# Three relational graph layers, then a residual add and layer normalization

A Trainium2 kernel in raw Bass, and a series of changes to it. Each change is traced through the code, then its result is given.

The vector engine turns the edge list into a plan: for each of 49 windows of 128 destination nodes, the range of edge chunks that reach it. For each layer the tensor engine multiplies every node tile by the root matrix and the eight relation matrices, and the relation products are stored to a DRAM table. The scalar engine names table rows, gpsimd gathers them into 32 slots of `gath`, the vector engine builds one-hot matrices in `hot`, and the tensor engine sums their products into `acc` in PSUM bank 0, one window after another. The vector engine adds root product and bias and applies the ReLU; in the last layer a sigmoid, the residual and the normalization replace the ReLU. Semaphores alone order the engines, among them `slots_free`, `arrived`, `hot_ready`, `acc_ready`, `h_ready` and `y_stored`.

## The reference

~~~python
import numpy as np
import jax
import jax.numpy as jnp
def _softmax(x, axis=-1):
    return jax.nn.softmax(x, axis=axis)
def _gelu(x):
    return jax.nn.gelu(x, approximate=True)
def _silu(x):
    return jax.nn.silu(x)
def _sigmoid(x):
    return jax.nn.sigmoid(x)
def _layernorm(x, axis=-1, eps=1e-05):
    m = jnp.mean(x, axis=axis, keepdims=True)
    v = jnp.var(x, axis=axis, keepdims=True)
    return (x - m) / jnp.sqrt(v + eps)
def _scatter_add(tgt, idx, src, axis=0):
    return tgt.at[idx].add(src)
def _segment_sum(src, seg, n):
    return jax.ops.segment_sum(src, seg, n)
kernel_name = 'mk_gnn_resnorm_d1_gnn_r8_704003'
def setup_inputs(seed: int=0):
    np.random.seed(seed)
    _w = jnp.asarray
    def _rec_inputs():
        import jax
        import jax.numpy as jnp
        _gk = jax.random.key(seed)
        x = -0.0003713 + 1 * jax.random.normal(jax.random.fold_in(_gk, 1), (6250, 256), jnp.float32)
        src = jax.random.randint(jax.random.fold_in(_gk, 2), (200000,), 0, 6250, jnp.int32)
        dst = jnp.minimum((6250 * jax.random.uniform(jax.random.fold_in(_gk, 3), (200000,)) ** 2.0).astype(jnp.int32), 49999)
        _o = jnp.argsort(dst, stable=True)
        src = src[_o]
        dst = dst[_o]
        edge_type_8 = jax.random.randint(jax.random.fold_in(_gk, 12), (200000,), 0, 8, jnp.int32)
        return (x, src, dst, edge_type_8)
    x, src, dst, edge_type_8 = _rec_inputs()
    def _L0_gnn_setup():
        import jax, jax.numpy as jnp
        import numpy as np
        N_NODES = 6250
        N_EDGES = 37500
        N_REL = 8
        D = 256
        N_LAYERS = 3
        def _rgcn_layer(x, W, root, bias, src, dst, seg):
            agg = jax.ops.segment_sum(x[src], seg, num_segments=N_REL * N_NODES)
            agg = agg.reshape(N_REL, N_NODES, -1)
            return jnp.einsum('rnd,rde->ne', agg, W) + x @ root + bias
        key = jax.random.key(seed)
        k1, k2, k3, k4, k5 = jax.random.split(key, 5)
        x = jax.random.normal(k1, (N_NODES, D), dtype=jnp.float32)
        scale = 1.0 / np.sqrt(D)
        weights = jax.random.normal(k2, (N_LAYERS, N_REL, D, D), dtype=jnp.float32) * scale
        roots = jax.random.normal(k3, (N_LAYERS, D, D), dtype=jnp.float32) * scale
        biases = jnp.zeros((N_LAYERS, D), dtype=jnp.float32)
        edge_index = jax.random.randint(k4, (2, N_EDGES), 0, N_NODES, dtype=jnp.int64)
        edge_type = jax.random.randint(k5, (N_EDGES,), 0, N_REL, dtype=jnp.int64)
        return {'x': x, 'weights': weights, 'roots': roots, 'biases': biases, 'edge_index': edge_index, 'edge_type': edge_type}
    _L0_gnn_all = _L0_gnn_setup()
    _L0_gnn_in = {k: v for k, v in _L0_gnn_all.items() if k in ('weights', 'roots', 'biases')}
    del _L0_gnn_all
    return {'x': x, 'src': src, 'dst': dst, 'edge_type_8': edge_type_8, 'L0_gnn_weights': _L0_gnn_in['weights'], 'L0_gnn_roots': _L0_gnn_in['roots'], 'L0_gnn_biases': _L0_gnn_in['biases']}
def reference(x, src, dst, edge_type_8, L0_gnn_weights, L0_gnn_roots, L0_gnn_biases):
    import jax
    import jax.numpy as jnp
    def _L0_gnn_ref(x, weights, roots, biases, edge_index, edge_type):
        import jax, jax.numpy as jnp
        import numpy as np
        N_NODES = 6250
        N_EDGES = 37500
        N_REL = 8
        D = 256
        N_LAYERS = 3
        def _rgcn_layer(x, W, root, bias, src, dst, seg):
            agg = jax.ops.segment_sum(x[src], seg, num_segments=N_REL * N_NODES)
            agg = agg.reshape(N_REL, N_NODES, -1)
            return jnp.einsum('rnd,rde->ne', agg, W) + x @ root + bias
        src, dst = (edge_index[0], edge_index[1])
        seg = edge_type * N_NODES + dst
        h = x
        for l in range(N_LAYERS - 1):
            h = jax.nn.relu(_rgcn_layer(h, weights[l], roots[l], biases[l], src, dst, seg))
        h = jax.nn.sigmoid(_rgcn_layer(h, weights[-1], roots[-1], biases[-1], src, dst, seg))
        return h
    edge_index = jnp.stack([src, dst])
    x = _layernorm(x + _L0_gnn_ref(x, L0_gnn_weights, L0_gnn_roots, L0_gnn_biases, edge_index, edge_type_8), axis=-1)
    return x
_drawn_inputs = setup_inputs
def setup_inputs(seed=0):
    import zlib
    import numpy as np
    out = dict(_drawn_inputs(seed))
    spreads = {'L0_gnn_biases': (0.0, 0.1)}
    factors = {}
    for name, (base, spread) in spreads.items():
        noise = np.random.default_rng([zlib.crc32(name.encode()), seed]).standard_normal(out[name].shape)
        drawn = base * np.exp(spread * noise) if base else spread * noise
        out[name] = jnp.asarray(drawn.astype(out[name].dtype))
    for name, factor in factors.items():
        out[name] = (out[name] * factor).astype(out[name].dtype)
    return out
~~~

## The kernel

This version passes the check below.

~~~python
import concourse.bass as bass
from concourse import mybir
from contextlib import ExitStack
F32 = mybir.dt.float32
I32 = mybir.dt.int32
ALU = mybir.AluOpType
ACT = mybir.ActivationFunctionType
AXX = mybir.AxisListType.X
ds = bass.ds
P = 128
SLOTS = 32
PAIRS = SLOTS // 2
LOG_PAIRS = PAIRS.bit_length() - 1
PLAN = 8
COLS = 512
NO_NODE = float(1 << 20)
FAR = 2048.0
def relational_graph_layers(nc, x, src, dst, edge_type, weights, roots, biases, out):
    N, D = x.shape
    E = src.shape[0]
    L, R = weights.shape[0], weights.shape[1]
    T = -(-N // P)
    LAST = N - (T - 1) * P
    C = -(-E // P)
    CB = -(-(C + SLOTS + 7) // P)
    CP = CB * P
    FULL = E // P
    FB = FULL // P
    KD = D // P
    RD = R * D
    YG = RD // COLS
    HG = YG // 2
    EPS = 1e-5
    ctx = ExitStack()
    with ctx:
        def sb(name, shape, dt=F32):
            return ctx.enter_context(nc.sbuf_tensor(name, shape, dt))
        def sem(name):
            return ctx.enter_context(nc.semaphore(name))
        ytab = [nc.dram_tensor(f"ytab{i}", (T * P, RD), F32).ap() for i in range(2)]
        yrow = [y.rearrange("n (r e) -> (n r) e", e=D) for y in ytab]
        w_sb = sb("w_sb", [P, L, KD, RD])
        root_sb = sb("root_sb", [P, L, KD, D])
        bias_sb = sb("bias_sb", [1, L * D])
        hroot = sb("hroot", [P, T, D])
        rows_t = sb("rows_t", [P, CP], I32)
        dst_t = sb("dst_t", [P, CP])
        node_no = sb("node_no", [P, T * P])
        ident = sb("ident", [P, P])
        ones = sb("ones", [P, P])
        nought = sb("nought", [1, D], mybir.dt.bfloat16)
        bias_all = sb("bias_all", [P, L, D])
        eps = sb("eps", [P, 1])
        plan = sb("plan", [1, (T + 1) * PLAN], I32)
        gath = sb("gath", [P, SLOTS, D])
        gath_flat = gath[:, :, :].rearrange("p s d -> p (s d)")
        rowslot = sb("rowslot", [P, SLOTS], I32)
        hot = sb("hot", [P, 4, P])
        xin = sb("xin", [P, 2, D])
        h_sb = sb("h_sb", [P, D])
        s_sb = sb("s_sb", [P, D])
        h_t = sb("h_t", [P, 2, KD, P])
        ystage = sb("ystage", [P, RD])
        stats = sb("stats", [P, 6])
        mv = sb("mv", [P, 2])
        std = sb("std", [P, 1])
        rstd = sb("rstd", [P, 1])
        z_sb = sb("z_sb", [P, D])
        o_sb = sb("o_sb", [P, D])
        late = w_sb[:, 1:3, :, :].rearrange("p l k n -> p (l k n)")
        rows_f = late[:, 0:CP]
        dst_f = late[:, CP:2 * CP]
        dst_v = late[:, 2 * CP:3 * CP]
        spread_hi = dst_v
        reach_lo = rows_f
        reach = dst_f
        spread = late[:, 3 * CP:4 * CP]
        chunk_no = gath_flat[:, 0:CP]
        src_r, typ_r, dst_r = (gath_flat[:, i * CP:(i + 1) * CP].bitcast(I32) for i in range(1, 4))
        part_no = sb("part_no", [P, 1])
        lo = sb("lo", [P, 1])
        hi = sb("hi", [P, 1])
        dlow = sb("dlow", [P, CB])
        dhigh = sb("dhigh", [P, CB])
        tri = sb("tri", [P, P])
        shift = sb("shift", [P, P])
        v = {name: sb(name, [P, 1]) for name in (
            "last_1", "from_end", "first_far", "first", "last", "is_window", "is_last", "first_quad",
            "last_quad", "quads", "same", "many", "share", "end", "end_up", "start", "twice")}
        vi = {name: sb(name, [P, 1], I32) for name in ("i0", "i1", "i2", "i3", "i4", "i5")}
        part_1 = sb("part_1", [P, 1])
        next_quad = sb("next_quad", [P, 1])
        counts = sb("counts", [P, 2])
        plan_c = sb("plan_c", [P, PLAN], I32)
        bank = [ctx.enter_context(nc.psum_tensor(f"bank{i}", [P, COLS], F32)) for i in range(8)]
        acc = bank[0]
        ps_t = [bank[1], bank[7]]
        ps_r = bank[2]
        ps_y = bank[3:3 + YG]
        consts_pool = sem("consts_pool")
        pads = sem("pads")
        edges_in = sem("edges_in")
        w0_in = sem("w0_in")
        late_in = sem("late_in")
        dve_step = sem("dve_step")
        edge_rows = sem("edge_rows")
        tr_ready = sem("tr_ready")
        tr_taken = sem("tr_taken")
        spread_ready = sem("spread_ready")
        span_ready = sem("span_ready")
        span_taken = sem("span_taken")
        steps_ready = sem("steps_ready")
        sum_ready = sem("sum_ready")
        plan_ready = sem("plan_ready")
        plan_in = sem("plan_in")
        x_in = [sem(f"x_in{i}") for i in range(2)]
        xt_done = sem("xt_done")
        ht_copied = sem("ht_copied")
        r_ready = sem("r_ready")
        r_taken = sem("r_taken")
        y_ready = sem("y_ready")
        y_taken = sem("y_taken")
        y_stored = [sem(f"y_stored{i}") for i in range(2)]
        slots_free = sem("slots_free")
        rows_ready = sem("rows_ready")
        gathered = [sem(f"gathered{i}") for i in range(SLOTS)]
        arrived = sem("arrived")
        hot_ready = sem("hot_ready")
        acc_ready = sem("acc_ready")
        acc_taken = sem("acc_taken")
        sig_done = sem("sig_done")
        res_in = sem("res_in")
        stats_done = sem("stats_done")
        std_done = sem("std_done")
        o_ready = sem("o_ready")
        norm_step = sem("norm_step")
        z_ready = sem("z_ready")
        h_ready = sem("h_ready")
        sum_done = sem("sum_done")
        bias_ready = sem("bias_ready")
        bias_taken = sem("bias_taken")
        res_done = sem("res_done")
        bn_done = sem("bn_done")
        o_stored = sem("o_stored")
        block = ctx.enter_context(nc.Block())
        def edge_view(a):
            return a[0:FB * P * P].rearrange("(b p e) -> p b e", p=P, e=P)
        MOST = T * CP // 2
        def planned(eng, t, k, least=0, most=MOST):
            return eng.value_load(plan[0:1, ds(t * PLAN + k, 1)], min_val=least, max_val=most)
        def window(eng, t):
            return planned(eng, t, 0), planned(eng, t, 1, 2), planned(eng, t, 2, 0, C // 2), planned(eng, t, 3)
        def totals(eng):
            end = planned(eng, T, 1, PAIRS)
            return end, end + planned(eng, T, 3)
        def column(c, n=1):
            return ds(nc.s_assert_within(c, 0, CP - n, skip_runtime_bounds_check_because=(
                "a window's steps end at most SLOTS + 6 chunks past its last chunk")), n)
        @block.sync
        def _(sp):
            sp.wait_ge(pads, 1)
            for raw, given in ((src_r, src), (typ_r, edge_type), (dst_r, dst)):
                sp.dma_start(raw[:, 0:FB * P].rearrange("p (b e) -> p b e", e=P),
                             edge_view(given)).then_inc(edges_in, 16)
                sp.dma_start(raw[0:FULL - FB * P, FB * P:(FB + 1) * P],
                             given[FB * P * P:FULL * P].rearrange("(p e) -> p e", e=P)).then_inc(edges_in, 16)
                sp.dma_start(raw[FULL - FB * P:FULL - FB * P + 1, FB * P:FB * P + E - FULL * P],
                             given[FULL * P:E].rearrange("(p e) -> p e", p=1)).then_inc(edges_in, 16)
            sp.dma_start(xin[:, 0, :], x[0:P, :]).then_inc(x_in[0], 16)
            sp.dma_start(w_sb[:, 0, :, :].rearrange("p k (r e) -> p k r e", e=D)[:, 0],
                         weights[0, :, 0:P, :].rearrange("r k e -> k r e")).then_inc(w0_in, 16)
            sp.dma_start(w_sb[:, 0, :, :].rearrange("p k (r e) -> p k r e", e=D)[:, 1],
                         weights[0, :, P:D, :].rearrange("r k e -> k r e")).then_inc(w0_in, 16)
            for l in range(L):
                sp.dma_start(root_sb[:, l, :, :], roots[l].rearrange("(k p) e -> p k e", p=P)).then_inc(w0_in, 16)
            sp.dma_start(bias_sb[:, :], biases.rearrange("(a l) e -> a (l e)", a=1)).then_inc(w0_in, 16)
            sp.dma_start(xin[:, 1, :], x[P:2 * P, :]).then_inc(x_in[1], 16)
            with sp.Fori(2, T - 2, 2) as t:
                for i in range(2):
                    sp.wait_ge(xt_done, t + i - 1)
                    sp.dma_start(xin[:, i, :], x[ds((t + i) * P, P), :]).then_inc(x_in[i], 16)
            sp.wait_ge(xt_done, T - 2)
            sp.dma_start(xin[0:LAST, 0, :], x[(T - 1) * P:N, :]).then_inc(x_in[0], 16)
            sp.wait_ge(plan_ready, 1)
            sp.dma_start(plan[0:1, :].rearrange("a (t k) -> a t k", k=PLAN), plan_c[0:T + 1, :]).then_inc(plan_in, 16)
            for l in range(1, L):
                for k in range(KD):
                    sp.dma_start(w_sb[:, l, k, :].rearrange("p (r e) -> p r e", e=D),
                                 weights[l, :, k * P:(k + 1) * P, :].rearrange("r k e -> k r e")).then_inc(late_in, 16)
            sp.wait_ge(plan_in, 16)
            total, _ = totals(sp)
            for l in range(L):
                with sp.Fori(0, total, PAIRS) as s:
                    landed = sp.snap((total * l + s) * (16 // PAIRS) + 16)
                    for i in range(SLOTS):
                        sp.wait_ge(gathered[i], landed)
                        if i % 2:
                            sp.sem_inc(arrived, 1)
        @block.gpsimd
        def _(pool):
            pool.iota(part_no[:, :], [[0, 1]], base=0, channel_multiplier=1,
                      allow_small_or_imprecise_dtypes=True).then_inc(consts_pool, 1)
            pool.iota(node_no[:, :], [[1, T * P]], base=0, channel_multiplier=0,
                      allow_small_or_imprecise_dtypes=True).then_inc(consts_pool, 1)
            pool.iota(chunk_no, [[1, CP]], base=1, channel_multiplier=0,
                      allow_small_or_imprecise_dtypes=True).then_inc(consts_pool, 1)
            pool.wait_ge(plan_in, 16)
            total, _ = totals(pool)
            for l in range(L):
                pool.wait_ge(y_stored[0], 16 * T * (l + 1))
                pool.wait_ge(y_stored[1], 16 * T * (l + 1))
                with pool.Fori(0, total, PAIRS) as s:
                    quads = pool.snap((total * l + s) >> 1)
                    for i in range(SLOTS):
                        if i % 4 == 0:
                            pool.wait_ge(rows_ready, quads + (i // 4 + 1))
                            pool.nop(nofuse=True)
                        pool.indirect_dma_start(
                            out=gath[:, i, :], out_offset=None, in_=yrow[l % 2],
                            in_offset=bass.IndirectOffsetOnAxis(ap=rowslot[:, i:i + 1], axis=0),
                        ).then_inc(gathered[i], 16)
        @block.scalar
        def _(act):
            def h_t_copy(n, i, again=True):
                act.wait_ge(xt_done, n + 1)
                if again:
                    act.wait_ge(y_ready, (n - 1) * YG)
                nc.scalar.copy(h_t[:, i, :, :].rearrange("p k m -> p (k m)"),
                               ps_t[i][:, 0:D]).then_inc(ht_copied, 1)
            def y_take(n, again=True):
                act.wait_ge(r_ready, n + 1)
                nc.scalar.copy(hroot[:, ds(n, 1), :], ps_r[:, 0:D]).then_inc(r_taken, 1)
                for half in range(2):
                    if again:
                        act.wait_ge(y_stored[half], n * 16)
                    for k in range(half * HG, (half + 1) * HG):
                        act.wait_ge(y_ready, n * YG + (k + 1))
                        nc.scalar.copy(ystage[:, k * COLS:(k + 1) * COLS], ps_y[k][:, :]).then_inc(y_taken, 1)
                    y_store(n, n, half, ytab[0])
            def y_store(n, t, half, table):
                act.wait_ge(y_taken, n * YG + (half + 1) * HG)
                w = HG * COLS
                act.dma_start(table[ds(t * P, P), half * w:(half + 1) * w],
                              ystage[:, half * w:(half + 1) * w]).then_inc(y_stored[half], 16)
            h_t_copy(0, 0, False)
            h_t_copy(1, 1, False)
            y_take(0, False)
            with act.Fori(1, T - 3, 2) as t:
                h_t_copy(t + 1, 0)
                y_take(t)
                h_t_copy(t + 2, 1)
                y_take(t + 1)
            h_t_copy(T - 1, 0)
            for t in (T - 2, T - 1):
                y_take(t)
            act.wait_ge(plan_in, 16)
            _, steps = totals(act)
            def name_rows(l, t):
                first, end, chunk, twice = window(act, t)
                new = planned(act, t, 4)
                used = act.snap(steps * l + twice + 2)
                with act.Fori(new, end, 2) as g:
                    act.wait_ge(slots_free, g + used)
                    nc.scalar.copy(rowslot[:, ds((g & (PAIRS - 2)) * 2, 4)],
                                   rows_t[:, column((chunk + (g - first)) * 2, 4)]).then_inc(rows_ready, 1)
            for l in range(L - 1):
                def store_both(t):
                    for half in range(2):
                        y_store((l + 1) * T + t, t, half, ytab[(l + 1) % 2])
                name_rows(l, 0)
                name_rows(l, 1)
                with act.Fori(2, T) as t:
                    name_rows(l, t)
                    store_both(t - 2)
                store_both(T - 2)
                store_both(T - 1)
            def last_steps(t):
                def at(lag):
                    return not isinstance(t, int) or 0 <= t - lag < T
                if at(1):
                    rows = LAST if isinstance(t, int) and t - 1 == T - 1 else P
                    if not isinstance(t, int) or t >= 2:
                        act.wait_ge(stats_done, t - 1)
                    act.dma_start(xin[0:rows, 0, :], x[ds((t - 1) * P, rows), :]).then_inc(res_in, 16)
                    act.wait_ge(sum_done, t)
                    nc.scalar.activation(hroot[:, ds(t - 1, 1), :], hroot[:, ds(t - 1, 1), :],
                                         ACT.Sigmoid).then_inc(sig_done, 1)
                if at(2):
                    act.wait_ge(stats_done, t - 1)
                    nc.scalar.activation(std[:, :], mv[:, 1:2], ACT.Sqrt, bias=eps[:, 0:1]).then_inc(std_done, 1)
                if at(3):
                    rows = LAST if isinstance(t, int) and t - 3 == T - 1 else P
                    act.wait_ge(o_ready, t - 2)
                    act.dma_start(out[ds((t - 3) * P, rows), :], o_sb[0:rows, :]).then_inc(o_stored, 16)
            for t in range(4):
                name_rows(L - 1, t)
                last_steps(t)
            with act.Fori(4, T) as t:
                name_rows(L - 1, t)
                last_steps(t)
            for t in range(T, T + 3):
                last_steps(t)
            act.wait_ge(o_stored, 16 * T)
        @block.vector
        def _(dve):
            chain = [0]
            def link(made):
                chain[0] += 1
                made.then_inc(dve_step, 1)
                dve.wait_ge(dve_step, chain[0])
            V = nc.vector
            V.memset(src_r[:, FB * P:CP], 0)
            V.memset(typ_r[:, FB * P:CP], 0)
            V.memset(rowslot[:, :], 0)
            V.memset(ones[:, :], 1.0)
            V.memset(nought[:, :], 0.0)
            V.memset(plan_c[:, :], 0)
            V.memset(eps[:, :], EPS)
            link(V.memset(dst_r[:, FB * P:CP], int(NO_NODE)))
            dve.sem_inc(pads, 1)
            dve.wait_ge(consts_pool, 3)
            V.tensor_scalar(ident[:, :], node_no[:, 0:P], part_no[:, 0:1], None, ALU.is_equal)
            V.tensor_scalar(tri[:, :], node_no[:, 0:P], part_no[:, 0:1], None, ALU.is_ge)
            V.tensor_scalar(lo[:, :], part_no[:, :], float(P), None, ALU.mult)
            V.tensor_scalar(hi[:, :], part_no[:, :], float(P), float(P), ALU.mult, ALU.add)
            V.tensor_scalar(v["is_window"][:, :], part_no[:, :], float(T), None, ALU.is_lt)
            V.tensor_scalar(v["is_last"][:, :], part_no[:, :], float(T - 1), None, ALU.is_ge)
            link(V.tensor_scalar(part_1[:, :], part_no[:, :], 1.0, None, ALU.add))
            V.tensor_scalar(shift[:, :], node_no[:, 0:P], part_1[:, 0:1], None, ALU.is_equal)
            dve.wait_ge(edges_in, 9 * 16)
            V.scalar_tensor_tensor(rows_f, src_r[:, :], float(R), typ_r[:, :], ALU.mult, ALU.add)
            link(V.tensor_copy(dst_f, dst_r[:, :]))
            dve.sem_inc(edge_rows, 1)
            link(V.scalar_tensor_tensor(dst_v, dst_f, NO_NODE / 2, dst_f, ALU.is_lt, ALU.mult))
            by_chunk = "p (b e) -> p b e"
            V.tensor_reduce(dlow[:, :], dst_f.rearrange(by_chunk, e=P), AXX, ALU.min)
            link(V.tensor_reduce(dhigh[:, :], dst_v.rearrange(by_chunk, e=P), AXX, ALU.max))
            for end, made in ((dlow, spread), (dhigh, spread_hi)):
                V.tensor_tensor(made.rearrange(by_chunk, e=P), ident[:, :].unsqueeze(1).broadcast_to([P, CB, P]),
                                end[:, :].unsqueeze(2).broadcast_to([P, CB, P]), ALU.mult).then_inc(spread_ready, 1)
            for i, to in enumerate((rows_t, dst_t)):
                for b in range(4):
                    dve.wait_ge(tr_ready, 4 * i + b + 1)
                    w = min(COLS, CP - b * COLS)
                    V.tensor_copy(to[:, b * COLS:b * COLS + w], bank[4 * i + b][:, 0:w]).then_inc(tr_taken, 1)
            for b in range(4):
                dve.wait_ge(span_ready, b + 1)
                w = min(COLS, CP - b * COLS)
                V.tensor_scalar(reach_lo[:, b * COLS:b * COLS + w], bank[b][:, 0:w], hi[:, 0:1], None,
                                ALU.is_lt).then_inc(span_taken, 1)
            dve.wait_ge(span_taken, 4)
            for b in range(4):
                dve.wait_ge(span_ready, b + 5)
                w = min(COLS, CP - b * COLS)
                V.scalar_tensor_tensor(reach[:, b * COLS:b * COLS + w], bank[4 + b][:, 0:w], lo[:, 0:1],
                                       reach_lo[:, b * COLS:b * COLS + w], ALU.is_ge, ALU.mult).then_inc(span_taken, 1)
            dve.wait_ge(span_taken, 8)
            link(V.tensor_tensor(reach_lo, reach, chunk_no, ALU.mult))
            link(V.tensor_reduce(v["last_1"][:, :], reach_lo, AXX, ALU.max))
            link(V.tensor_scalar(spread, chunk_no, -1.0, FAR + 1, ALU.mult, ALU.add))
            link(V.tensor_tensor(reach_lo, reach, spread, ALU.mult))
            link(V.tensor_reduce(v["from_end"][:, :], reach_lo, AXX, ALU.max))
            link(V.tensor_scalar(v["first_far"][:, :], v["from_end"][:, :], -1.0, FAR, ALU.mult, ALU.add))
            link(V.tensor_scalar(v["first"][:, :], v["first_far"][:, :], float(C - 1), None, ALU.min))
            link(V.scalar_tensor_tensor(v["last"][:, :], v["last_1"][:, :], -1.0, v["first"][:, :], ALU.add, ALU.max))
            V.tensor_copy(vi["i0"][:, :], v["first"][:, :])
            link(V.tensor_copy(vi["i1"][:, :], v["last"][:, :]))
            V.tensor_scalar(vi["i2"][:, :], vi["i0"][:, :], 2, None, ALU.arith_shift_right)
            link(V.tensor_scalar(vi["i3"][:, :], vi["i1"][:, :], 2, None, ALU.arith_shift_right))
            V.tensor_copy(v["end"][:, :], vi["i3"][:, :])
            link(V.tensor_copy(v["first_quad"][:, :], vi["i2"][:, :]))
            link(V.scalar_tensor_tensor(v["last_quad"][:, :], v["first_quad"][:, :], 1.0, v["end"][:, :], ALU.add, ALU.max))
            link(V.tensor_scalar(next_quad[:, :], v["last_quad"][:, :], 1.0, None, ALU.add))
            dve.sem_inc(steps_ready, 1)
            link(V.tensor_tensor(v["many"][:, :], next_quad[:, :], v["first_quad"][:, :], ALU.subtract))
            link(V.tensor_tensor(v["quads"][:, :], v["many"][:, :], v["is_window"][:, :], ALU.mult))
            dve.wait_ge(sum_ready, 1)
            link(V.scalar_tensor_tensor(v["same"][:, :], v["first_quad"][:, :], 1.0, acc[:, 0:1], ALU.add, ALU.is_equal))
            link(V.scalar_tensor_tensor(counts[:, 1:2], v["quads"][:, :], 2.0, v["same"][:, :], ALU.is_ge, ALU.mult))
            link(V.tensor_tensor(counts[:, 0:1], v["quads"][:, :], counts[:, 1:2], ALU.subtract))
            dve.sem_inc(steps_ready, 1)
            dve.wait_ge(sum_ready, 2)
            V.tensor_scalar(v["end"][:, :], acc[:, 2:3], 2.0, None, ALU.mult)
            V.tensor_scalar(plan_c[:, 3:4], acc[:, 3:4], 2.0, None, ALU.mult)
            V.tensor_scalar(v["twice"][:, :], counts[:, 0:1], 2.0, None, ALU.mult)
            link(V.tensor_scalar(v["share"][:, :], counts[:, 1:2], 2.0, None, ALU.mult))
            link(V.tensor_tensor(v["start"][:, :], v["end"][:, :], v["twice"][:, :], ALU.subtract))
            V.tensor_copy(plan_c[:, 4:5], v["start"][:, :])
            V.tensor_tensor(plan_c[:, 0:1], v["start"][:, :], v["share"][:, :], ALU.subtract)
            V.tensor_scalar(plan_c[:, 2:3], v["first_quad"][:, :], 2.0, None, ALU.mult)
            link(V.tensor_scalar(vi["i4"][:, :], v["end"][:, :], float(PAIRS - 1), None, ALU.add))
            link(V.tensor_scalar(vi["i5"][:, :], vi["i4"][:, :], LOG_PAIRS, LOG_PAIRS, ALU.arith_shift_right, ALU.arith_shift_left))
            link(V.tensor_tensor(v["end_up"][:, :], vi["i5"][:, :], v["end"][:, :], ALU.subtract))
            link(V.tensor_tensor(v["many"][:, :], v["end_up"][:, :], v["is_last"][:, :], ALU.mult))
            link(V.tensor_tensor(plan_c[:, 1:2], v["many"][:, :], v["end"][:, :], ALU.add))
            dve.sem_inc(plan_ready, 1)
            dve.wait_ge(plan_in, 16)
            _, steps = totals(dve)
            def one_hots(l, t, between=None):
                first, end, chunk, twice = window(dve, t)
                used = dve.snap(steps * l + twice + (PAIRS - 1))
                nodes = dve.snap(t * P)
                second = dve.snap(first + 2)
                def quad(g):
                    c = dve.snap((chunk + (g - first)) * 2)
                    wanted = [dve.snap(g + used + j) for j in range(2)]
                    of = [c, dve.snap(c + 2)]
                    for j in range(2):
                        dve.wait_ge(slots_free, wanted[j])
                        V.tensor_tensor(hot[:, 2 * j:2 * j + 2, :],
                                        node_no[:, ds(nodes, P)].unsqueeze(1).broadcast_to([P, 2, P]),
                                        dst_t[:, column(of[j], 2)].unsqueeze(2).broadcast_to([P, 2, P]),
                                        ALU.is_equal).then_inc(hot_ready, 1)
                if between:
                    between[0]()
                quad(first)
                if between:
                    between[1]()
                with dve.Fori(second, end, 2) as g:
                    quad(g)
            def flat(ap):
                return ap.rearrange("p a d -> p (a d)")
            def layer_sum(l, t, to):
                dve.wait_ge(acc_ready, l * T + t + 1)
                V.tensor_tensor(s_sb[:, :], acc[:, 0:D], flat(hroot[:, ds(t, 1), :]), ALU.add).then_inc(acc_taken, 1)
                dve.wait_ge(acc_taken, l * T + t + 1)
                return V.tensor_tensor(to, s_sb[:, :], bias_all[:, l, :], ALU.add)
            def next_h(l, t):
                layer_sum(l, t, z_sb[:, :]).then_inc(z_ready, 1)
                dve.wait_ge(z_ready, l * T + t + 1)
                V.tensor_scalar(h_sb[:, :], z_sb[:, :], 0.0, None, ALU.max).then_inc(h_ready, 1)
            def empty_products(n, t):
                dve.wait_ge(r_ready, n + 1)
                V.tensor_copy(flat(hroot[:, ds(t, 1), :]), ps_r[:, 0:D]).then_inc(r_taken, 1)
                for half in range(2):
                    dve.wait_ge(y_stored[half], n * 16)
                    for k in range(half * HG, (half + 1) * HG):
                        dve.wait_ge(y_ready, n * YG + (k + 1))
                        V.tensor_copy(ystage[:, k * COLS:(k + 1) * COLS], ps_y[k][:, :]).then_inc(y_taken, 1)
            def h_t_copy(n):
                dve.wait_ge(xt_done, n + 1)
                V.tensor_copy(h_t[:, 0, :, :].rearrange("p k m -> p (k m)"), ps_t[0][:, 0:D]).then_inc(ht_copied, 1)
            dve.wait_ge(bias_ready, 1)
            V.tensor_copy(bias_all[:, 0, :], bank[0][:, 0:D])
            V.tensor_copy(bias_all[:, 1, :], bank[0][:, D:2 * D])
            V.tensor_copy(bias_all[:, 2, :], ps_t[1][:, 0:D]).then_inc(bias_taken, 1)
            for l in range(L - 1):
                def n(t):
                    return (l + 1) * T + t
                def after_products(t, lag):
                    if lag:
                        empty_products(n(t) - 1, t - 1)
                    h_t_copy(n(t))
                one_hots(l, 0)
                one_hots(l, 1, (lambda: next_h(l, 0), lambda: after_products(0, False)))
                with dve.Fori(2, T) as t:
                    one_hots(l, t, (lambda: next_h(l, t - 1), lambda: after_products(t - 1, True)))
                next_h(l, T - 1)
                after_products(T - 1, True)
                empty_products(n(T - 1), T - 1)
            def last_steps(t):
                def at(lag):
                    return not isinstance(t, int) or 0 <= t - lag < T
                if at(0):
                    layer_sum(L - 1, t, flat(hroot[:, ds(t, 1), :])).then_inc(sum_done, 1)
                if at(2):
                    dve.wait_ge(std_done, t - 1)
                    if not isinstance(t, int) or t >= 3:
                        dve.wait_ge(o_stored, 16 * (t - 2))
                    V.reciprocal(rstd[:, :], std[:, :]).then_inc(norm_step, 1)
                    dve.wait_ge(norm_step, t - 1)
                    V.tensor_scalar(o_sb[:, :], z_sb[:, :], mv[:, 0:1],
                                    rstd[:, 0:1], ALU.subtract, ALU.mult).then_inc(o_ready, 1)
                if at(1):
                    dve.wait_ge(sig_done, t)
                    dve.wait_ge(res_in, 16 * t)
                    if not isinstance(t, int) or t >= 2:
                        dve.wait_ge(o_ready, t - 1)
                    V.tensor_tensor(z_sb[:, :], hroot[:, ds(t - 1, 1), :].rearrange("p a d -> p (a d)"),
                                    xin[:, 0, :], ALU.add).then_inc(res_done, 1)
                    dve.wait_ge(res_done, t)
                    V.bn_stats(stats[:, :], z_sb[:, :]).then_inc(bn_done, 1)
                    dve.wait_ge(bn_done, t)
                    dve.nop(nofuse=True)
                    V.bn_aggr(mv[:, :], stats[:, :]).then_inc(stats_done, 1)
            for t in range(3):
                one_hots(L - 1, t)
                last_steps(t)
            with dve.Fori(3, T) as t:
                one_hots(L - 1, t)
                last_steps(t)
            for t in range(T, T + 2):
                last_steps(t)
        @block.tensor
        def _(pe):
            mm = nc.tensor.matmul
            pe.sem_inc(slots_free, PAIRS)
            pe.wait_ge(edge_rows, 1)
            for i, given in enumerate((rows_f, dst_f)):
                for b in range(CB):
                    made = nc.tensor.transpose(bank[4 * i + b // 4][:, (b % 4) * P:(b % 4 + 1) * P],
                                               given[:, b * P:(b + 1) * P], ident[:, :])
                    if b % 4 == 3 or b == CB - 1:
                        made.then_inc(tr_ready, 1)
            pe.wait_ge(tr_taken, 8)
            for i, given in enumerate((spread, spread_hi)):
                pe.wait_ge(spread_ready, i + 1)
                for b in range(4):
                    w = min(COLS, CP - b * COLS)
                    mm(bank[4 * i + b][:, 0:w], lhsT=ones[:, :], rhs=given[:, b * COLS:b * COLS + w],
                       start=True, stop=True).then_inc(span_ready, 1)
            pe.wait_ge(span_taken, 8)
            pe.wait_ge(w0_in, 16 * (KD + L + 1))
            def transposed(given, i):
                for k in range(KD):
                    made = nc.tensor.transpose(ps_t[i][:, k * P:(k + 1) * P], given[:, k * P:(k + 1) * P], ident[:, :])
                made.then_inc(xt_done, 1)
            def x_tile(n, i, again=True):
                pe.wait_ge(x_in[i], 8 * (n - i) + 16)
                if again:
                    pe.wait_ge(ht_copied, n - 1)
                transposed(xin[:, i, :], i)
            def products(n, i, l, again=True):
                pe.wait_ge(ht_copied, n + 1)
                if again:
                    pe.wait_ge(r_taken, n)
                for k in range(KD):
                    made = mm(ps_r[:, 0:D], lhsT=h_t[:, i, k, :], rhs=root_sb[:, l, k, :],
                              start=(k == 0), stop=(k == KD - 1))
                made.then_inc(r_ready, 1)
                for g in range(YG):
                    if again:
                        pe.wait_ge(y_taken, n * YG + (g + 1 - YG))
                    for k in range(KD):
                        made = mm(ps_y[g][:, :], lhsT=h_t[:, i, k, :], rhs=w_sb[:, l, k, g * COLS:(g + 1) * COLS],
                                  start=(k == 0), stop=(k == KD - 1))
                    made.then_inc(y_ready, 1)
            x_tile(0, 0, False)
            x_tile(1, 1, False)
            products(0, 0, 0, False)
            pe.wait_ge(steps_ready, 1)
            mm(acc[:, 0:1], lhsT=shift[:, :], rhs=next_quad[:, :], start=True, stop=True).then_inc(sum_ready, 1)
            x_tile(2, 0)
            products(1, 1, 0)
            x_tile(3, 1)
            products(2, 0, 0)
            pe.wait_ge(steps_ready, 2)
            mm(acc[:, 2:4], lhsT=tri[:, :], rhs=counts[:, :], start=True, stop=True).then_inc(sum_ready, 1)
            with pe.Fori(3, T - 3, 2) as t:
                x_tile(t + 1, 0)
                products(t, 1, 0)
                x_tile(t + 2, 1)
                products(t + 1, 0, 0)
            x_tile(T - 1, 0)
            products(T - 2, 1, 0)
            products(T - 1, 0, 0)
            pe.wait_ge(plan_in, 16)
            mm(bank[0][:, 0:2 * D], lhsT=ones[0:1, :], rhs=bias_sb[0:1, 0:2 * D], start=True, stop=True)
            mm(ps_t[1][:, 0:D], lhsT=ones[0:1, :], rhs=bias_sb[0:1, 2 * D:3 * D],
               start=True, stop=True).then_inc(bias_ready, 1)
            pe.wait_ge(bias_taken, 1)
            total, steps = totals(pe)
            def add_steps(l, t, meanwhile=None):
                if meanwhile:
                    meanwhile()
                first, end, twice = planned(pe, t, 0), planned(pe, t, 1, 2), planned(pe, t, 3)
                step = pe.snap(steps * l + twice)
                before = pe.snap(total * l + 2)
                mm(acc[:, 0:D], lhsT=nought[0:1, 0:P], rhs=nought[0:1, :], start=True, stop=False)
                with pe.Fori(first, end, 2) as g:
                    at = pe.snap((g & (PAIRS - 2)) * (2 * D))
                    of = [at] + [pe.snap(at + i * D) for i in range(1, 4)]
                    wanted = [pe.snap(g + step + (j + 1)) for j in range(2)]
                    pe.wait_ge(arrived, g + before)
                    for i in range(4):
                        if i % 2 == 0:
                            pe.wait_ge(hot_ready, wanted[i // 2])
                        made = mm(acc[:, 0:D], lhsT=hot[:, i, :], rhs=gath_flat[:, ds(of[i], D)],
                                  start=False, stop=False)
                        if i % 2:
                            made.then_inc(slots_free, 1)
                mm(acc[:, 0:D], lhsT=nought[0:1, 0:P], rhs=nought[0:1, :], start=False, stop=True).then_inc(acc_ready, 1)
            def transpose_h(l, t):
                pe.wait_ge(h_ready, l * T + t + 1)
                transposed(h_sb, 0)
            for l in range(L - 1):
                def n(t):
                    return (l + 1) * T + t
                def between(t):
                    products(n(t) - 1, 0, l + 1)
                    transpose_h(l, t)
                add_steps(l, 0)
                if l == 0:
                    pe.wait_ge(late_in, 16 * (L - 1) * KD)
                add_steps(l, 1, lambda: transpose_h(l, 0))
                with pe.Fori(2, T) as t:
                    add_steps(l, t, lambda: between(t - 1))
                between(T - 1)
                products(n(T - 1), 0, l + 1)
            add_steps(L - 1, 0)
            with pe.Fori(1, T) as t:
                pe.wait_ge(acc_taken, (L - 1) * T + t)
                add_steps(L - 1, t)
_INS = ['x', 'src', 'dst', 'edge_type_8', 'L0_gnn_weights', 'L0_gnn_roots', 'L0_gnn_biases']
def kernel(**inputs):
    import numpy as _np
    import concourse.bacc as _bacc
    from concourse import mybir as _mybir
    from concourse.bass_utils import run_bass_kernel_spmd as _run
    nc = _bacc.Bacc("TRN2", target_bir_lowering=False, num_devices=1)
    arrays, args = {}, []
    for name in _INS:
        a = _np.ascontiguousarray(inputs[name])
        arrays[f"in_{name}"] = a
        args.append(nc.dram_tensor(f"in_{name}", a.shape, _mybir.dt.from_np(a.dtype), kind="ExternalInput").ap())
    out = nc.dram_tensor("out_0", inputs['x'].shape, _mybir.dt.float32, kind="ExternalOutput").ap()
    relational_graph_layers(nc, *args, out)
    r = _run(nc, [arrays], core_ids=[0])
    return r.results[0]["out_0"]
~~~

## The check

Each version is built for the chip and then run in the instruction-level simulator with its race detector on. The run must end, and the outputs must be finite and agree with the reference within bounds. A version can fail by a data race (a PSUM bank conflict among them), a semaphore race, a deadlock, NaN or inf, wrong values, a read of memory that it has not written, or a refusal by the build. The simulator fills memory that was never written with NaN and refuses most reads of bytes that still belong to an earlier tile.

## Change 1, to the kernel above

~~~diff
--- before.py
+++ after.py
@@ -22,7 +22,7 @@
     T = -(-N // P)
     LAST = N - (T - 1) * P
     C = -(-E // P)
-    CB = -(-(C + SLOTS + 7) // P)
+    CB = -(-(C + SLOTS + 3) // P)
     CP = CB * P
     FULL = E // P
     FB = FULL // P
@@ -67,6 +67,9 @@
         rstd = sb("rstd", [P, 1])
         z_sb = sb("z_sb", [P, D])
         o_sb = sb("o_sb", [P, D])
+        src_r = sb("src_r", [P, CP], I32)
+        typ_r = sb("typ_r", [P, CP], I32)
+        dst_r = sb("dst_r", [P, CP], I32)
         late = w_sb[:, 1:3, :, :].rearrange("p l k n -> p (l k n)")
         rows_f = late[:, 0:CP]
         dst_f = late[:, CP:2 * CP]
@@ -76,7 +79,6 @@
         reach = dst_f
         spread = late[:, 3 * CP:4 * CP]
         chunk_no = gath_flat[:, 0:CP]
-        src_r, typ_r, dst_r = (gath_flat[:, i * CP:(i + 1) * CP].bitcast(I32) for i in range(1, 4))
         part_no = sb("part_no", [P, 1])
         lo = sb("lo", [P, 1])
         hi = sb("hi", [P, 1])
@@ -155,7 +157,7 @@
             return end, end + planned(eng, T, 3)
         def column(c, n=1):
             return ds(nc.s_assert_within(c, 0, CP - n, skip_runtime_bounds_check_because=(
-                "a window's steps end at most SLOTS + 6 chunks past its last chunk")), n)
+                "a window's steps end at most SLOTS + 1 chunks past its last chunk")), n)
         @block.sync
         def _(sp):
             sp.wait_ge(pads, 1)
@@ -191,7 +193,7 @@
             total, _ = totals(sp)
             for l in range(L):
                 with sp.Fori(0, total, PAIRS) as s:
-                    landed = sp.snap((total * l + s) * (16 // PAIRS) + 16)
+                    landed = sp.snap((total * l + s) * 2 + 16)
                     for i in range(SLOTS):
                         sp.wait_ge(gathered[i], landed)
                         if i % 2:
@@ -367,9 +369,8 @@
             link(V.tensor_copy(vi["i1"][:, :], v["last"][:, :]))
             V.tensor_scalar(vi["i2"][:, :], vi["i0"][:, :], 2, None, ALU.arith_shift_right)
             link(V.tensor_scalar(vi["i3"][:, :], vi["i1"][:, :], 2, None, ALU.arith_shift_right))
-            V.tensor_copy(v["end"][:, :], vi["i3"][:, :])
-            link(V.tensor_copy(v["first_quad"][:, :], vi["i2"][:, :]))
-            link(V.scalar_tensor_tensor(v["last_quad"][:, :], v["first_quad"][:, :], 1.0, v["end"][:, :], ALU.add, ALU.max))
+            V.tensor_copy(v["first_quad"][:, :], vi["i2"][:, :])
+            link(V.tensor_copy(v["last_quad"][:, :], vi["i3"][:, :]))
             link(V.tensor_scalar(next_quad[:, :], v["last_quad"][:, :], 1.0, None, ALU.add))
             dve.sem_inc(steps_ready, 1)
             link(V.tensor_tensor(v["many"][:, :], next_quad[:, :], v["first_quad"][:, :], ALU.subtract))
@@ -396,12 +397,11 @@
             dve.sem_inc(plan_ready, 1)
             dve.wait_ge(plan_in, 16)
             _, steps = totals(dve)
-            def one_hots(l, t, between=None):
+            def one_hots(l, t):
                 first, end, chunk, twice = window(dve, t)
                 used = dve.snap(steps * l + twice + (PAIRS - 1))
                 nodes = dve.snap(t * P)
-                second = dve.snap(first + 2)
-                def quad(g):
+                with dve.Fori(first, end, 2) as g:
                     c = dve.snap((chunk + (g - first)) * 2)
                     wanted = [dve.snap(g + used + j) for j in range(2)]
                     of = [c, dve.snap(c + 2)]
@@ -411,13 +411,6 @@
                                         node_no[:, ds(nodes, P)].unsqueeze(1).broadcast_to([P, 2, P]),
                                         dst_t[:, column(of[j], 2)].unsqueeze(2).broadcast_to([P, 2, P]),
                                         ALU.is_equal).then_inc(hot_ready, 1)
-                if between:
-                    between[0]()
-                quad(first)
-                if between:
-                    between[1]()
-                with dve.Fori(second, end, 2) as g:
-                    quad(g)
             def flat(ap):
                 return ap.rearrange("p a d -> p (a d)")
             def layer_sum(l, t, to):
@@ -447,16 +440,14 @@
             for l in range(L - 1):
                 def n(t):
                     return (l + 1) * T + t
-                def after_products(t, lag):
-                    if lag:
-                        empty_products(n(t) - 1, t - 1)
+                one_hots(l, 0)
+                next_h(l, 0)
+                h_t_copy(n(0))
+                with dve.Fori(1, T) as t:
+                    one_hots(l, t)
+                    next_h(l, t)
+                    empty_products(n(t) - 1, t - 1)
                     h_t_copy(n(t))
-                one_hots(l, 0)
-                one_hots(l, 1, (lambda: next_h(l, 0), lambda: after_products(0, False)))
-                with dve.Fori(2, T) as t:
-                    one_hots(l, t, (lambda: next_h(l, t - 1), lambda: after_products(t - 1, True)))
-                next_h(l, T - 1)
-                after_products(T - 1, True)
                 empty_products(n(T - 1), T - 1)
             def last_steps(t):
                 def at(lag):
@@ -560,13 +551,11 @@
                start=True, stop=True).then_inc(bias_ready, 1)
             pe.wait_ge(bias_taken, 1)
             total, steps = totals(pe)
-            def add_steps(l, t, meanwhile=None):
-                if meanwhile:
-                    meanwhile()
-                first, end, twice = planned(pe, t, 0), planned(pe, t, 1, 2), planned(pe, t, 3)
+            def add_steps(l, t):
+                first, end, chunk, twice = window(pe, t)
+                mm(acc[:, 0:D], lhsT=nought[0:1, 0:P], rhs=nought[0:1, :], start=True, stop=False)
                 step = pe.snap(steps * l + twice)
                 before = pe.snap(total * l + 2)
-                mm(acc[:, 0:D], lhsT=nought[0:1, 0:P], rhs=nought[0:1, :], start=True, stop=False)
                 with pe.Fori(first, end, 2) as g:
                     at = pe.snap((g & (PAIRS - 2)) * (2 * D))
                     of = [at] + [pe.snap(at + i * D) for i in range(1, 4)]
@@ -586,16 +575,14 @@
             for l in range(L - 1):
                 def n(t):
                     return (l + 1) * T + t
-                def between(t):
+                add_steps(l, 0)
+                transpose_h(l, 0)
+                if l == 0:
+                    pe.wait_ge(late_in, 16 * (L - 1) * KD)
+                with pe.Fori(1, T) as t:
+                    add_steps(l, t)
                     products(n(t) - 1, 0, l + 1)
                     transpose_h(l, t)
-                add_steps(l, 0)
-                if l == 0:
-                    pe.wait_ge(late_in, 16 * (L - 1) * KD)
-                add_steps(l, 1, lambda: transpose_h(l, 0))
-                with pe.Fori(2, T) as t:
-                    add_steps(l, t, lambda: between(t - 1))
-                between(T - 1)
                 products(n(T - 1), 0, l + 1)
             add_steps(L - 1, 0)
             with pe.Fori(1, T) as t:
~~~

The change gives `src_r`, `typ_r` and `dst_r` their own SBUF tensors, plans windows of at least one quad, replaces the peeled and interleaved work with plain window loops, and computes `landed` with a factor of 2 instead of `16 // PAIRS`. Two things are to be checked: whether all SBUF tensors fit in a partition together, and whether each `gathered[i]` reaches `landed` in every round.

Every `sb(...)` tensor stays allocated until `ctx` closes, and a one-partition tensor still takes its bytes on all 128. Per partition `w_sb` takes 49152 bytes, `hroot` 50176, `gath` 32768 with `SLOTS` still 32, and `node_no` 25088; `w_sb` through `o_sb` sum to 204524 before padding. The Trainium skill's page "SBUF — State Buffer" leaves 224 − 16 = 208 KiB, or 212992 bytes. `CP` is 1664, so `src_r` takes 6656 bytes and brings the sum to 211180. At most 1812 bytes remain, and `typ_r` needs 6656. The build cannot place it.

Each gpsimd round adds 16 to every `gathered[i]`, so round r ends at 16r + 16. `PAIRS` is 16, so `landed` is now 32r + 16. Round 1 waits for 48, a slot's third gather. That gather needs `slots_free` from steps of round 1, those steps need `arrived` above 16, and the sync engine adds that only after this wait. This second fault is a deadlock at run time; the allocation fails earlier, while the program is being built.

Verdict: the build refuses it.

Result: the version was refused by the build.

~~~text
AssertionError: ran out of SBUF while allocating tensor typ_r (dt.int32[128, 1664]); need 6656B, have 1536B (base=227808, top=229344)
  line 604, in kernel: relational_graph_layers(nc, *args, out)
  line 71, in relational_graph_layers: typ_r = sb("typ_r", [P, CP], I32)
  line 37, in sb: return ctx.enter_context(nc.sbuf_tensor(name, shape, dt))
~~~

## Change 2, to the kernel above

~~~diff
--- before.py
+++ after.py
@@ -560,13 +560,11 @@
                start=True, stop=True).then_inc(bias_ready, 1)
             pe.wait_ge(bias_taken, 1)
             total, steps = totals(pe)
-            def add_steps(l, t, meanwhile=None):
-                if meanwhile:
-                    meanwhile()
-                first, end, twice = planned(pe, t, 0), planned(pe, t, 1, 2), planned(pe, t, 3)
+            def add_steps(l, t):
+                first, end, chunk, twice = window(pe, t)
+                mm(acc[:, 0:D], lhsT=nought[0:1, 0:P], rhs=nought[0:1, :], start=True, stop=False)
                 step = pe.snap(steps * l + twice)
                 before = pe.snap(total * l + 2)
-                mm(acc[:, 0:D], lhsT=nought[0:1, 0:P], rhs=nought[0:1, :], start=True, stop=False)
                 with pe.Fori(first, end, 2) as g:
                     at = pe.snap((g & (PAIRS - 2)) * (2 * D))
                     of = [at] + [pe.snap(at + i * D) for i in range(1, 4)]
@@ -586,16 +584,14 @@
             for l in range(L - 1):
                 def n(t):
                     return (l + 1) * T + t
-                def between(t):
+                add_steps(l, 0)
+                transpose_h(l, 0)
+                if l == 0:
+                    pe.wait_ge(late_in, 16 * (L - 1) * KD)
+                with pe.Fori(1, T) as t:
+                    add_steps(l, t)
                     products(n(t) - 1, 0, l + 1)
                     transpose_h(l, t)
-                add_steps(l, 0)
-                if l == 0:
-                    pe.wait_ge(late_in, 16 * (L - 1) * KD)
-                add_steps(l, 1, lambda: transpose_h(l, 0))
-                with pe.Fori(2, T) as t:
-                    add_steps(l, t, lambda: between(t - 1))
-                between(T - 1)
                 products(n(T - 1), 0, l + 1)
             add_steps(L - 1, 0)
             with pe.Fori(1, T) as t:
~~~

The change rewrites the tensor engine's `add_steps` without its `meanwhile` argument, reads the plan through `window`, and issues `products` and `transpose_h` after `add_steps` inside a loop from 1. Two things are to be checked: whether the opening matmul on `acc` comes only after the vector engine has read the previous window's sum, and whether the tensor engine's order still meets the vector engine's waits on `xt_done` and `r_ready`.

`layer_sum` reads `acc[:, 0:D]` and waits for its own `acc_taken`; then come `z_sb`, the wait on `z_ready`, and the write of `h_sb` that raises `h_ready`. `transpose_h(l, t)` waits for that `h_ready` and ends each loop trip, so the opening matmul of window t + 1 stands behind the read of window t. Layer 0's window 0 follows `bias_taken`, a later layer's follows `transpose_h` of window 48, and the last layer's loop waits on `acc_taken`.

Write A, P, T for `add_steps`, `products`, `transpose_h`. The kernel above issues A0 T0 A1 P0 T1 A2 P1 T2 and ends A48 P47 T48 P48. The new loop issues the same sequence. T(t) raises `xt_done` to n(t) + 1, which `h_t_copy(n(t))` awaits; P(t−1) raises `r_ready` to n(t), which `empty_products(n(t) - 1, ...)` awaits. The vector engine takes P(t−2), then T(t−1), before the later quads that A(t) needs. The `late_in` wait still precedes P0, the first user of the late weights.

Verdict: it passes the check.

Result: the version passed the check.

## Change 3, on top of change 2

~~~diff
--- before.py
+++ after.py
@@ -22,7 +22,7 @@
     T = -(-N // P)
     LAST = N - (T - 1) * P
     C = -(-E // P)
-    CB = -(-(C + SLOTS + 7) // P)
+    CB = -(-(C + SLOTS + 3) // P)
     CP = CB * P
     FULL = E // P
     FB = FULL // P
@@ -155,7 +155,7 @@
             return end, end + planned(eng, T, 3)
         def column(c, n=1):
             return ds(nc.s_assert_within(c, 0, CP - n, skip_runtime_bounds_check_because=(
-                "a window's steps end at most SLOTS + 6 chunks past its last chunk")), n)
+                "a window's steps end at most SLOTS + 1 chunks past its last chunk")), n)
         @block.sync
         def _(sp):
             sp.wait_ge(pads, 1)
@@ -367,9 +367,8 @@
             link(V.tensor_copy(vi["i1"][:, :], v["last"][:, :]))
             V.tensor_scalar(vi["i2"][:, :], vi["i0"][:, :], 2, None, ALU.arith_shift_right)
             link(V.tensor_scalar(vi["i3"][:, :], vi["i1"][:, :], 2, None, ALU.arith_shift_right))
-            V.tensor_copy(v["end"][:, :], vi["i3"][:, :])
-            link(V.tensor_copy(v["first_quad"][:, :], vi["i2"][:, :]))
-            link(V.scalar_tensor_tensor(v["last_quad"][:, :], v["first_quad"][:, :], 1.0, v["end"][:, :], ALU.add, ALU.max))
+            V.tensor_copy(v["first_quad"][:, :], vi["i2"][:, :])
+            link(V.tensor_copy(v["last_quad"][:, :], vi["i3"][:, :]))
             link(V.tensor_scalar(next_quad[:, :], v["last_quad"][:, :], 1.0, None, ALU.add))
             dve.sem_inc(steps_ready, 1)
             link(V.tensor_tensor(v["many"][:, :], next_quad[:, :], v["first_quad"][:, :], ALU.subtract))
@@ -400,8 +399,7 @@
                 first, end, chunk, twice = window(dve, t)
                 used = dve.snap(steps * l + twice + (PAIRS - 1))
                 nodes = dve.snap(t * P)
-                second = dve.snap(first + 2)
-                def quad(g):
+                with dve.Fori(first, end, 2) as g:
                     c = dve.snap((chunk + (g - first)) * 2)
                     wanted = [dve.snap(g + used + j) for j in range(2)]
                     of = [c, dve.snap(c + 2)]
@@ -411,13 +409,6 @@
                                         node_no[:, ds(nodes, P)].unsqueeze(1).broadcast_to([P, 2, P]),
                                         dst_t[:, column(of[j], 2)].unsqueeze(2).broadcast_to([P, 2, P]),
                                         ALU.is_equal).then_inc(hot_ready, 1)
-                if between:
-                    between[0]()
-                quad(first)
-                if between:
-                    between[1]()
-                with dve.Fori(second, end, 2) as g:
-                    quad(g)
             def flat(ap):
                 return ap.rearrange("p a d -> p (a d)")
             def layer_sum(l, t, to):
@@ -447,16 +438,14 @@
             for l in range(L - 1):
                 def n(t):
                     return (l + 1) * T + t
-                def after_products(t, lag):
-                    if lag:
-                        empty_products(n(t) - 1, t - 1)
+                one_hots(l, 0)
+                next_h(l, 0)
+                h_t_copy(n(0))
+                with dve.Fori(1, T) as t:
+                    one_hots(l, t)
+                    next_h(l, t)
+                    empty_products(n(t) - 1, t - 1)
                     h_t_copy(n(t))
-                one_hots(l, 0)
-                one_hots(l, 1, (lambda: next_h(l, 0), lambda: after_products(0, False)))
-                with dve.Fori(2, T) as t:
-                    one_hots(l, t, (lambda: next_h(l, t - 1), lambda: after_products(t - 1, True)))
-                next_h(l, T - 1)
-                after_products(T - 1, True)
                 empty_products(n(T - 1), T - 1)
             def last_steps(t):
                 def at(lag):
~~~

The change lets a window have a single quad, shrinks the padding in `CB`, and makes the vector engine finish `one_hots` before `next_h`, `empty_products` and `h_t_copy` for each window. Two things are to be checked: whether the new vector order leaves no cycle of waits with the tensor and scalar engines, and whether single-quad windows keep `plan_c`, `slots_free` and the columns reached within `CP` consistent.

Trip t of the vector engine is `one_hots(l, t)`, `next_h(l, t)`, `empty_products` for t−1, `h_t_copy`; the tensor engine's is `add_steps(l, t)`, `products` for t−1, `transpose_h(l, t)`. `one_hots` needs `slots_free` from `add_steps(l, t)`, which stands behind `transpose_h(l, t-1)`, whose `h_ready` came a trip earlier. The products for t−1 need `ht_copied` and `r_taken` from trip t−1. `empty_products` needs those products and the stores of window t−2; the scalar engine issues these after `name_rows(l, t)`, whose counts `add_steps(l, t)` has met. `h_t_copy` needs `transpose_h(l, t)`, which follows. No wait closes a circle.

With one quad, `is_ge` 2.0 gives `counts[:, 1:2]` 0 and `counts[:, 0:1]` 1. Then `first` equals `new`, `end` is 2 higher before the last window's rounding, and one trip raises `slots_free` twice and `rows_ready` once.

`last_quad` is at most 1562 >> 2 = 390, ending at column 1563. Rounding to `PAIRS` adds at most 14 steps, 28 columns, reaching 1591. `CB` is ceil(1598 / 128) = 13, so `CP` is 1664.

Verdict: it passes the check.

Result: the version passed the check.

## Change 4, to the kernel above

~~~diff
--- before.py
+++ after.py
@@ -551,6 +551,8 @@
                 products(t, 1, 0)
                 x_tile(t + 2, 1)
                 products(t + 1, 0, 0)
+            pe.wait_ge(steps_ready, 2)
+            mm(acc[:, 2:4], lhsT=tri[:, :], rhs=counts[:, :], start=True, stop=True).then_inc(sum_ready, 1)
             x_tile(T - 1, 0)
             products(T - 2, 1, 0)
             products(T - 1, 0, 0)
~~~

The change adds a second wait for `steps_ready` 2 and a second matmul of `tri` and `counts` into `acc[:, 2:4]`, with another increment of `sum_ready`, after the tensor engine's tile loop. Two things are to be checked: whether the vector engine's reads of `acc[:, 2:4]` are ordered against the added write, and whether each wait on `sum_ready` still stands for the matmul whose result it guards.

`acc` is `bank[0]`. The vector engine raises `steps_ready` to 2 after `counts`, waits for `sum_ready` 2, and only then reads `acc[:, 2:3]` and, into `plan_c[:, 3:4]`, `acc[:, 3:4]`. The matmul after `products(2, 0, 0)` brings `sum_ready` to 2 and releases these reads. The added `pe.wait_ge(steps_ready, 2)` is met by the same increment, which precedes them. Besides that wait, between the two matmuls the tensor engine waits only on `x_in`, `ht_copied`, `r_taken` and `y_taken`, raised in this phase by DMAs and the scalar engine. `plan_in`, the first count awaited by the tensor engine that follows the reads, is awaited after the added matmul. So its write of bank 0 is unordered against the read of `acc[:, 3:4]`.

`sum_ready` goes to 1 with the `shift` matmul, 2 with the earlier `tri` matmul and 3 with the added one. Matmuls complete in program order, so the waits for 1 and 2 still stand for the first two. Nothing waits for 3. Rewriting equal values does not help: the Trainium skill's page "PSUM — Partial Sum Buffer" makes two engines on one bank and quadrant at once a collision that can corrupt the read. This is a data race.

Verdict: it fails with a data race.

Result: the version failed with a data race.

~~~text
PsumBankConflict: PSUM bank conflict (core 0): PE WRITE(bank0) and the earlier DVE READ(bank0) both use PSUM bank 0, partitions 0-31, and nothing orders them: the earlier instruction is DVE instruction #62 and engine PE is only synchronized with DVE instructions through #60. Two engines may not access one 2048-byte PSUM bank within the same 32-partition quadrant at the same time, reads included and whether or not their bytes overlap (here partitions 0-127 on DVE and 0-127 on PE): the bank is one single-ported RAM per partition and the hardware does not arbitrate. On trn2 the NEFF runs to completion and NRT reports TRAINIUM_NC_ERROR_TYPE_PSUM_COLLISION (NRT_EXEC_COMPLETED_WITH_ERR, code 1004), a colliding read can return corrupted data and a colliding Activation or DVE write is mostly dropped; measured for every pairing of a PE write, an Activation read or write and a DVE read or write in one block, clean across quadrants and across banks. Order the two with a semaphore wait, or put them on different banks. (neuron-cc's scheduler fences such pairs, in a pass concourse does not run; Tile serializes the accesses to each PSUM bank.)
[cut]
~~~

## Change 5, on top of change 3

~~~diff
--- before.py
+++ after.py
@@ -67,6 +67,9 @@
         rstd = sb("rstd", [P, 1])
         z_sb = sb("z_sb", [P, D])
         o_sb = sb("o_sb", [P, D])
+        src_r = sb("src_r", [P, CP], I32)
+        typ_r = sb("typ_r", [P, CP], I32)
+        dst_r = sb("dst_r", [P, CP], I32)
         late = w_sb[:, 1:3, :, :].rearrange("p l k n -> p (l k n)")
         rows_f = late[:, 0:CP]
         dst_f = late[:, CP:2 * CP]
@@ -395,7 +398,7 @@
             dve.sem_inc(plan_ready, 1)
             dve.wait_ge(plan_in, 16)
             _, steps = totals(dve)
-            def one_hots(l, t, between=None):
+            def one_hots(l, t):
                 first, end, chunk, twice = window(dve, t)
                 used = dve.snap(steps * l + twice + (PAIRS - 1))
                 nodes = dve.snap(t * P)
~~~

The change adds separate SBUF tensors named `src_r`, `typ_r` and `dst_r`, leaves the later views of `gath_flat` under those names in place, and drops the `between` parameter from `one_hots`. Two things are to be checked: whether the SBUF tensors still fit in a partition together, and whether the memsets, loads and reads of `src_r`, `typ_r` and `dst_r` all resolve to the same fully written bytes.

The three added `sb(...)` lines come directly after `o_sb`, and each enters its tensor into `ctx`, which holds it to the end. `gath` keeps 32768 bytes per partition, `w_sb` 49152, `hroot` 50176, `node_no` 25088 and `ystage` 8192; everything from `w_sb` through `o_sb` is 204524 bytes before padding. The Trainium skill's page "SBUF — State Buffer" puts the usable partition at 224 KiB less 16 KiB of descriptor scratch, 212992 bytes, so at most 8468 are free. `CB` is 13 and `CP` 1664, so each added tensor takes 1664 × 4 = 6656 bytes. `src_r` fits and leaves at most 1812. `typ_r` does not fit, and the build stops there.

The names themselves would be consistent. The line `src_r, typ_r, dst_r = (gath_flat[:, i * CP:(i + 1) * CP].bitcast(I32) for i in range(1, 4))` runs later and rebinds all three before any engine block uses them, so memsets, loads and reads share the `gath_flat` views. Rebinding a name gives no bytes back, so the unused tensors still count. `between` is not named in the body of `one_hots`, and dropping it changes nothing.

Verdict: the build refuses it.

Result: the version was refused by the build.

~~~text
AssertionError: ran out of SBUF while allocating tensor typ_r (dt.int32[128, 1664]); need 6656B, have 1536B (base=227808, top=229344)
  line 605, in kernel: relational_graph_layers(nc, *args, out)
  line 71, in relational_graph_layers: typ_r = sb("typ_r", [P, CP], I32)
  line 37, in sb: return ctx.enter_context(nc.sbuf_tensor(name, shape, dt))
~~~
